# A change to a kernel

A Trainium2 kernel in raw Bass. Each change is traced through the code before it is run; then its result is given, and at the end why.

## The inputs

From the reference program:

~~~python
kernel_name = 'mk_xattn_ffn_d2_seqx_r4_6cc0a0'
~~~

The reference program's inputs, by name, type and shape:

~~~text
x: float32 [4, 512, 256]
ctx_768: float32 [4, 1024, 192]
L0_xattn_w_q: float32 [256, 1024]
L0_xattn_w_k: float32 [192, 1024]
L0_xattn_w_v: float32 [192, 1024]
L0_xattn_w_o: float32 [1024, 256]
L0_xattn_b_o: float32 [256]
L0_ffn_gate_weight: float32 [32, 256]
L0_ffn_e_score_correction_bias: float32 [32]
L0_ffn_experts_gate_up: float32 [32, 256, 256]
L0_ffn_experts_down: float32 [32, 256, 128]
L0_ffn_shared_gate_w: float32 [256, 256]
L0_ffn_shared_up_w: float32 [256, 256]
L0_ffn_shared_down_w: float32 [256, 256]
L1_xattn_Wq: float32 [256, 1024]
L1_xattn_Wk: float32 [192, 1024]
L1_xattn_Wv: float32 [192, 1024]
L1_xattn_Wo: float32 [1024, 256]
L1_xattn_bo: float32 [256]
L1_ffn_up: float32 [8, 512, 256]
L1_ffn_gate: float32 [8, 512, 256]
L1_ffn_down: float32 [8, 256, 512]
L1_ffn_router: float32 [8, 256]
L1_ffn_w_up_s: float32 [512, 256]
L1_ffn_w_gate_s: float32 [512, 256]
L1_ffn_w_down_s: float32 [256, 512]
~~~

## The kernel

This version passes the check below. Parts that the changes do not touch are left out, as marked.

~~~python
import concourse.bass as bass
from concourse import mybir
from contextlib import ExitStack
F32 = mybir.dt.float32
F32R = mybir.dt.float32r
I32 = mybir.dt.int32
ALU = mybir.AluOpType
ACT = mybir.ActivationFunctionType
AX = mybir.AxisListType
ds = bass.ds
P = 128
BATCH, SEQ, DIM = 4, 512, 256
SKV, CTXD = 1024, 192
HEADS, DH = 16, 64
TOK = BATCH * SEQ
NT = TOK // P
KD = DIM // P
HP = HEADS // 2
QT = SEQ // P
KVT = SKV // P
WCOL = (KD + 2) * P + DIM
VCOL = 4 * P
MCOL = 2 * KD * P + DIM
BANK = 512
BLK = TOK // BANK
# ... lines 26 to 31 left out
SORTED = LAYERS[1]
TILES = NT + SORTED["experts"] - 1
# ... lines 34 to 36 left out
ECOL = GATE_UP + SORTED["per"] * DIM
WIDE = DIM + 1
def build(nc, x, ctx_top, ctx_bot, layer_in, out):
# ... lines 40 to 42 left out
    with stack:
        def sb(where, name, shape, dt=F32):
            return where.enter_context(nc.sbuf_tensor(name, shape, dt))
        def sems(where, prefix, names):
            return {n: where.enter_context(nc.semaphore(f"{prefix}_{n}")) for n in names.split()}
        ident = sb(stack, "ident", [P, P])
        ones = sb(stack, "ones", [P, DH])
        xnT_hi = sb(stack, "xnT_hi", [P, KD, TOK], F32R)
        xnT_lo = sb(stack, "xnT_lo", [P, KD, TOK], F32R)
        xres = sb(stack, "xres", [P, NT, DIM])
        ctx_stage = sb(stack, "ctx_stage", [P, SKV])
        ctx_scope = stack.enter_context(scope())
        ctx_hi = sb(ctx_scope, "ctx_hi", [P, 2, SKV], F32R)
        ctx_lo = sb(ctx_scope, "ctx_lo", [P, 2, SKV], F32R)
        ctx_hl = sb(ctx_scope, "ctx_hl", [P, 2, SKV], F32R)
        first_chunk = ctx_stage[:, 0:MCOL]
        sorted_rows = ctx_stage[:, 0:2 * WIDE].rearrange("p (t d) -> p t d", d=WIDE)
        rt_stage = ctx_stage[:, MCOL:MCOL + KD * LAYERS[0]["experts"]]
# ... lines 61 to 70 stand in the diff
                                          "mt mrow mdma qk exp acc total inv pv norm ohi olo out added staged chi clo "
                                          "raw1 raw2 pad stat link var sqrt scale xn xn_even tr xhi xlo kept acc1")
        def attention_phase(tag, weights, value_weights, bias, xres, prefetch, source=None, again=False, keep=False, clear=()):
            with scope() as s:
                raw = sb(s, tag + "raw", [P, WCOL])
                raw_v = sb(s, tag + "raw_v", [P, VCOL])
                w_split = sb(s, tag + "w_split", [P, 2, 2, WCOL], F32R)
                wv = sb(s, tag + "wv", [P, 2, VCOL], F32R)
                k_st = sb(s, tag + "k_st", [P, 2, 2, SKV], F32R)
                k_hs = sb(s, tag + "k_hs", [P, 2, 2, SKV], F32R)
                q_hh = sb(s, tag + "q_hh", [P, 2, 2, SEQ], F32R)
                q_lm = sb(s, tag + "q_lm", [P, 2, 2, SEQ], F32R)
                v = sb(s, tag + "v", [P, 2, KVT, 2 * P])
                probs = sb(s, tag + "probs", [P, 2, KVT, SEQ])
                psums = sb(s, tag + "psums", [P, 2, SEQ])
                row_max = sb(s, tag + "row_max", [P, QT, 32 + 1])
                inv = sb(s, tag + "inv", [P, SEQ])
                o_split = sb(s, tag + "o_split", [P, 2, SEQ], F32R)
                bias_sb = sb(s, tag + "bias_sb", [P, DIM])
# ... lines 90 to 92 left out
                xn = sb(s, tag + "xn", [P, 2, DIM])
                sem = attention_sems | sems(s, tag, "x0 x1 id top bot chi0 clo0 clo1" if source is not None else "")
                flat = probs[:, :, :, :].rearrange("p h n q -> p (h n q)")
                bottom = flat[:, 4 * BANK:6 * BANK]
                xn_first = flat[:, 6 * BANK:8 * BANK].rearrange("p (t d) -> p t d", d=DIM)
                raw_of = {1: flat[:, 14 * BANK:14 * BANK + WCOL], 2: flat[:, 12 * BANK:12 * BANK + WCOL]}
                with nc.Block() as block:
                    O = bank(4)
                    SEGMENTS = BATCH * HP
# ... lines 102 to 105 left out
                    LAST = slice((QT - 1) * P, SEQ)
# ... lines 107 to 126 left out
                    def batches_of(b):
                        return [(c, n * QT) for n, c in enumerate((b + 1, b - 1)) if 0 <= c < BATCH and (n == 0 or c < BATCH - 1)]
                    GROUPS = {}
                    for b in range(BATCH):
                        for place, (c, column) in enumerate(batches_of(b)):
                            for half in range(2):
                                GROUPS[b * HP + 5 + 2 * place + half] = (2 * c + half, column + 2 * half)
# ... lines 134 to 153 left out
                    def prepares(i):
                        return i // HP * 2 + i % HP if i % HP < 2 and (i // HP < BATCH - 1 or again) else None
                    @block.sync
                    def _(sp):
# ... lines 158 to 174 left out
                        def load_weights(n):
                            if n > 2:
                                sp.wait_ge(sem["wlo"], n if n > 3 else 1)
                            sp.dma_start(raw_weights(n), weights[n % HP, :, :]).then_inc(sem[f"raw{n}" if n in raw_of else "raw"], 16)
# ... lines 179 to 188 left out
                        def segment(i):
                            keep_rows(i)
                            n = prepares(i)
                            if n is not None:
                                nb = (i // HP + 1) % BATCH
# ... lines 194 to 212 left out
                            if i + 2 == SEGMENTS:
                                sp.wait_ge(sem["clo"], 2 * (BATCH if again else BATCH - 1))
                                prefetch(sp)
                        if source is not None:
                            sp.dma_start(xres[:, 0:QT, :], source[:, 0:QT, :]).then_inc(sem["x0"], 16)
# ... lines 218 to 225 left out
                        if source is not None:
                            sp.dma_start(xres[:, QT:NT, :], source[:, QT:NT, :]).then_inc(sem["x1"], 16)
# ... lines 228 to 240 left out
                    def _(pool):
# ... lines 242 to 253 left out
                        def segment(i):
                            n = 0
                            heads = range(2 if i + 1 < SEGMENTS else 1)
                            for kv in range(1, KVT):
                                for h in heads:
# ... lines 259 to 262 left out
                                    nc.gpsimd.tensor_tensor(psums[:, h, :], a, probs[:, h, kv, :], ALU.add).then_inc(sem["acc"], 1)
# ... lines 264 to 267 left out
                            if n is not None:
                                part, hi, lo = ((slice(0, P), ctx_hi, ctx_lo), (slice(DH, P), ctx_hl, ctx_hl))[n % 2]
# ... lines 270 to 274 left out
                                nc.gpsimd.tensor_tensor(lo[part, par, :], ctx_stage[part, :], hi[part, par, :], ALU.subtract)\
# ... lines 276 to 297 left out
                                nc.gpsimd.memset(k_hs[DH:DH + 1, par, h, :].bitcast(F32), -1.0).then_inc(sem["one"], 1)
                        pool.wait_ge(sem["one"], 4)
# ... lines 300 to 304 left out
                    def _(act):
# ... lines 306 to 343 left out
                        def normalise(to, b, g, t, n):
                            act.wait_ge(sem["scale"], b + 2)
                            nc.scalar.activation(to, xres[:, 2 * g + t, :], ACT.Identity, bias=shift[:, n:n + 1], scale=rstd[:, n:n + 1])\
# ... lines 347 to 356 left out
                        def high_rows(n, g, place):
                            act.wait_ge(sem["tr"], n + 1)
                            nc.scalar.activation(xnT_hi[:, :, group_columns(g)], group_bank(place), ACT.Copy).then_inc(sem["xhi"], 1)
# ... lines 360 to 421 left out
                    def _(dve):
# ... lines 423 to 445 left out
                        def maximum(i, qt):
# ... lines 447 to 449 left out
                            nc.vector.reduce_max(row_max[:, qt, 0:33:32],
                                                 psum[:, 0:4 * BANK].rearrange("p (h k) -> p h k", h=2), axis=AX.X).then_inc(sem["max"], 1)
# ... lines 452 to 465 left out
                        def last_sums(kvs):
                            for kv in kvs:
# ... lines 468 to 471 left out
                                nc.vector.tensor_tensor(psums[:, 1, :], a, probs[:, 1, kv, :], ALU.add).then_inc(sem["acc1"], 1)
# ... lines 473 to 486 left out
                        def add_output(i):
                            for half in range(2):
                                t = i // HP * QT + 2 * half
                                rows = xres[:, t:t + 2, :].rearrange("p t d -> p (t d)")
# ... lines 491 to 494 left out
                                nc.vector.tensor_tensor(rows, bank_of_output(i, half), rows, ALU.add).then_inc(sem["added"], 1)
                        def statistics(b, step):
# ... lines 497 to 499 left out
                            for t in range(QT):
                                nc.vector.bn_stats(stats[:, column + t, :], xres[:, c * QT + t, :]).then_inc(sem["stat"], 1)
# ... lines 502 to 506 left out
                        def variance(b):
                            c = columns_of(b)
                            me, se, mo, so = (stats[:, c, i] for i in (1, 2, 4, 5))
                            nc.vector.tensor_tensor(total_of[:, c], me, mo, ALU.add).then_inc(sem["link"], 1)
                            nc.vector.tensor_tensor(var[:, c], se, so, ALU.add).then_inc(sem["link"], 1)
                            link(b, 3, nc.vector.tensor_tensor(dif[:, c], me, mo, ALU.subtract))
                            link(b, 4, nc.vector.scalar_tensor_tensor(dif[:, c], dif[:, c], DIM / 4.0, dif[:, c], ALU.mult, ALU.mult))
                            link(b, 5, nc.vector.tensor_tensor(var[:, c], var[:, c], dif[:, c], ALU.add))
                            nc.vector.tensor_scalar(var[:, c], var[:, c], 1.0 / DIM, EPS, ALU.mult, ALU.add).then_inc(sem["var"], 1)
# ... lines 516 to 523 left out
                        def outer_scales(b):
                            c = columns_of(b)
                            link(b, 9, nc.vector.tensor_scalar(dif[:, c], dif[:, c], -0.5, 1.5, ALU.mult, ALU.add))
# ... lines 527 to 529 left out
                        def low_rows(n, g, place):
                            dve.wait_ge(sem["xhi"], n + 1)
                            cols = group_columns(g)
                            nc.vector.tensor_tensor(xnT_lo[:, :, cols], group_bank(place), xnT_hi[:, :, cols], ALU.subtract)\
                                .then_inc(sem["xlo"], 1)
# ... lines 535 to 537 left out
                        def low_context(n):
                            dve.wait_ge(sem["chi0"], n + 1)
                            part, stage, hi, lo = ((slice(0, P), ctx_stage[:, :], ctx_hi, ctx_lo), (slice(DH, P), bottom, ctx_hl, ctx_hl))[n]
                            nc.vector.tensor_tensor(lo[part, 0, half_of(0)], stage[part, half_of(0)], hi[part, 0, half_of(0)], ALU.subtract)\
                                .then_inc(sem["clo0"], 1)
                        def add_bias(b):
# ... lines 544 to 548 left out
                            rows = xres[:, b * QT:(b + 1) * QT, :]
                            nc.vector.tensor_tensor(rows, rows, bias_sb[:, :].unsqueeze(1).broadcast_to([P, QT, DIM]), ALU.add)\
# ... lines 551 to 597 left out
                        for g in range(2):
                            nc.vector.tensor_scalar(xn_first[:, 2 * g, :], xres[:, 2 * g, :], rstd[:, 2 * g:2 * g + 1],
                                                    shift[:, 2 * g:2 * g + 1], ALU.mult, ALU.add).then_inc(sem["xn_even"], 1)
# ... lines 601 to 626 left out
                    def _(pe):
# ... lines 628 to 657 left out
                        def queries(i):
# ... lines 659 to 663 left out
                            if i % HP == 0:
                                pe.wait_ge(sem["xlo"], 2 if i == 0 else number(i - 2) + 1)
                            rows, par = slice(i // HP * SEQ, (i // HP + 1) * SEQ), (i + 1) % 2
# ... lines 667 to 763 left out
                        def output(i, half):
                            n = i + 3
                            if half == 0:
                                if i + 1 in GROUPS:
                                    pe.wait_ge(sem["xlo"], number(i + 1) + 1)
# ... lines 769 to 777 left out
                            for t in range(2):
                                rows = slice((2 * half + t) * P, (2 * half + t + 1) * P)
# ... lines 780 to 841 left out
                        pe.wait_ge(sem["one"], 4)
# ... lines 843 to 848 left out
        expert_sems = sems(stack, "e", "rt pad ready rhi rlo logits copied turned scores step bias const picked counted taken placed "
# ... lines 850 to 857 left out
        def expert_phase(tag, cfg, bias, packed, xres, dispatch=None, prefetch=(None, None), wipe=None, clear=(), ahead=None):
            E, per, G = cfg["experts"], cfg["per"], cfg["groups"]
            chunks = cfg["shared"] + (E * per if dispatch is None else 0)
            with scope() as s:
# ... lines 862 to 872 left out
                xn = sb(s, tag + "xn", [P, NT - TAIL, DIM]) if dispatch is None else dispatch[0][:, TAIL:NT, 0:DIM]
# ... lines 874 to 877 left out
                late = sb(s, tag + "late", [P, TILES * SORTED["experts"]])
# ... lines 879 to 884 left out
                if dispatch is not None:
                    rows, slot_of, expert_of = dispatch
                    index, slots, tile_expert = (sb(s, tag + n, [P, n_]) for n, n_ in
                                                 (("index", TILES), ("slots", NT), ("tile_expert", TILES)))
# ... lines 889 to 898 left out
                sent = [s.enter_context(nc.semaphore(f"{tag}sent{n}")) for n in range(NT)] if dispatch else []
# ... lines 900 to 903 left out
                with nc.Block() as block:
# ... lines 905 to 932 left out
                    def _(sp):
# ... lines 934 to 936 left out
                        if dispatch is not None:
                            sp.dma_start(rows[:, 0:TAIL, 0:DIM], normal[0:TAIL * P, :].rearrange("(t p) d -> p t d", p=P)).then_inc(sem["kept"], 16)
# ... lines 939 to 958 left out
                    def _(pool):
                        pool.sem_inc(sem["wlo"], 2)
                        for part in (rt_hi, rt_lo):
                            nc.gpsimd.memset(part.bitcast(F32), 0.0).then_inc(sem["pad"], 1)
                        if dispatch is not None:
                            nc.gpsimd.iota(rows[:, :, DIM], pattern=[[P, NT]], base=0, channel_multiplier=1,
                                           allow_small_or_imprecise_dtypes=True).then_inc(sem["token"], 1)
# ... lines 966 to 971 left out
                        if wipe is not None:
                            nc.gpsimd.memset(zeros[:, 0:DIM], 0.0).then_inc(sem["zero"], 1)
                            nc.gpsimd.iota(zeros[:, DIM:WIDE], pattern=[[0, 1]], base=TOK, channel_multiplier=1,
# ... lines 975 to 981 left out
                        for u in HELPED:
                            if u % BLK == 2 and u > BLK and u < SHARED_UNITS:
                                low_weights(*divmod(u // BLK + 1, 2))
                            pool.wait_ge(sem["hhi"], u + 1)
                            nc.gpsimd.tensor_tensor(hid_lo[:, u % 4, :], hid[:, u % 2, :], hid_hi[:, u % 4, :], ALU.subtract)\
                                .then_inc(sem["hlo"], 1)
# ... lines 988 to 992 left out
                        if dispatch is not None:
                            pool.wait_ge(sem["placed"], 1)
                            pool.wait_ge(sem["kept"], 16)
                            pool.wait_ge(sem["token"], 1)
                            for t in range(NT):
                                nc.gpsimd.indirect_dma_start(sorted_x, bass.IndirectOffsetOnAxis(ap=slot_of[:, t:t + 1], axis=0),
                                                             rows[:, t, :], None).then_inc(sent[t], 16)
# ... lines 1000 to 1003 left out
                    def _(act):
# ... lines 1005 to 1007 left out
                        def unit(j, u):
                            k = j * ROUND
                            if u % BLK == 2 and not (isinstance(j, int) and (j, u) in ((0, 2), (ROUNDS - 1, ROUND - 2))):
                                c = u // BLK + 1
                                act.wait_ge(sem["down"], k + BLK * c)
                                split(j, c)
                            act.wait_ge(sem["gu"], k + (u + 1))
                            act.wait_ge(sem["mul"], k + (u + 1))
                            nc.scalar.activation(act_g[:, u % 2, :], bank(u % 2), ACT.Silu).then_inc(sem["silu"], 1)
                            act.wait_ge(sem["mul"], k + (u + 3))
                            act.wait_ge(sem["down"], k + (u + 1))
                            nc.scalar.activation(hid_hi[:, u % 4, :], hid[:, u % 2, :], ACT.Copy).then_inc(sem["hhi"], 1)
# ... lines 1020 to 1022 left out
                        def normalise(g):
                            n = 2 * g + 1
                            act.wait_ge(sem["scale"], 1)
                            nc.scalar.activation(xn[:, n, :], xres[:, TAIL + n, :], ACT.Identity, bias=shift[:, n:n + 1],
                                                 scale=rstd[:, n:n + 1]).then_inc(sem["xn_odd"], 1)
                        def high_rows(g):
                            act.wait_ge(sem["tr"], g + 1)
                            nc.scalar.activation(xnT_hi[:, :, group_columns(g)], group_bank(g), ACT.Copy).then_inc(sem["xhi"], 1)
# ... lines 1031 to 1062 left out
                        if ahead is not None:
                            act.wait_ge(sem["placed"], 1)
                            act.wait_ge(sem["gu"], UNITS)
                            ahead[1](act)
                    @block.vector
                    def _(dve):
                        dve.sem_inc(sem["mul"], 2)
                        dve.sem_inc(sem["fma"], 4)
                        def add(j, u):
                            k = j * ROUND
                            dve.wait_ge(sem["down"], k + (u + 5))
                            dve.wait_ge(sem["fma"], k + (u + 1))
                            for n in range(TB):
                                t = (u % BLK) * TB + n
                                acc = xres[:, t, :]
                                last = nc.vector.scalar_tensor_tensor(
                                    acc, bank(4 + 2 * (u % 2) + n // 2)[:, (n % 2) * DIM:(n % 2 + 1) * DIM],
                                    weights_of[:, ds(j * (2 * NT) + ((u // BLK) * NT + t), 1)], acc, ALU.mult, ALU.add)
                            last.then_inc(sem["fma"], 1)
                        def unit(j, u):
                            k = j * ROUND
                            number = k + u if isinstance(j, int) else None
                            dve.wait_ge(sem["silu"], k + (u + 1))
                            if number is not None and number - 2 in HELPED:
                                dve.wait_ge(sem["hlo"], number - 1)
                            nc.vector.tensor_tensor(hid[:, u % 2, :], bank(2 + u % 2), act_g[:, u % 2, :], ALU.mult)\
                                .then_inc(sem["mul"], 1)
                            if number in STEPS:
                                next(choosing, None)
                            if u >= 2:
                                add(j, u - 2)
                            if number in HELPED:
                                return
                            if number == HELPED.stop:
                                dve.wait_ge(sem["hlo"], HELPED.stop)
                            dve.wait_ge(sem["hhi"], k + (u + 1))
                            nc.vector.tensor_tensor(hid_lo[:, u % 4, :], hid[:, u % 2, :], hid_hi[:, u % 4, :], ALU.subtract)\
                                .then_inc(sem["hlo"], 1)
# ... lines 1101 to 1110 left out
                        def pick(v, k, n, eq, gt, sel, start):
# ... lines 1112 to 1120 left out
                            link(nc.vector.reduce_sum(need[:, :], gt[:, :, :], axis=AX.X))
                            link(nc.vector.tensor_scalar(need[:, :], need[:, :], -1.0, float(k), ALU.mult, ALU.add))
                            yield
                            link(nc.vector.tensor_tensor_scan(flat(sel[:, :, :]), flat(start[:, :, :]), flat(eq[:, :, :]), 0.0,
                                                              ALU.mult, ALU.add))
                            link(nc.vector.tensor_tensor(sel[:, :, :], sel[:, :, :], wide(need[:, :], n), ALU.is_le))
                            link(nc.vector.tensor_tensor(eq[:, :, :], eq[:, :, :], sel[:, :, :], ALU.mult))
                            link(nc.vector.tensor_tensor(sel[:, :, :], gt[:, :, :], eq[:, :, :], ALU.add))
                        def sort_tokens():
# ... lines 1130 to 1132 left out
                            link(nc.vector.tensor_tensor_scan(tile_expert[:, :], index[:, :], index[:, :], 0.0, ALU.mult, ALU.add))
                            link(nc.vector.tensor_scalar(index[:, :], tile_expert[:, :], -1.0, None, ALU.add))
# ... lines 1135 to 1138 left out
                            link(nc.vector.tensor_tensor_scan(upto[:, :, :].rearrange("p e t -> p (e t)"),
                                                              over[:, :, :].rearrange("p e t -> p (e t)"),
                                                              held[:, :, :].rearrange("p e t -> p (e t)"), 0.0, ALU.mult, ALU.add))
# ... lines 1142 to 1144 left out
                            link(nc.vector.reduce_sum(tiles[:, :], over[:, :, :], axis=AX.X))
                            link(nc.vector.memset(need[:, 0:E], 1.0))
                            link(nc.vector.tensor_tensor_scan(end[:, :], need[:, 0:E], tiles[:, :], 0.0, ALU.mult, ALU.add))
                            yield
                            link(nc.vector.tensor_tensor(past[:, :, :], end[:, :].unsqueeze(1).broadcast_to([P, TILES, E]),
                                                         index[:, :].unsqueeze(2).broadcast_to([P, TILES, E]), ALU.is_le))
                            link(nc.vector.reduce_sum(tile_expert[:, :], past[:, :, :], axis=AX.X))
                            link(nc.vector.tensor_scalar(expert_of[:, :], tile_expert[:, :], E - 1.0, None, ALU.min))
# ... lines 1153 to 1156 left out
                            link(nc.vector.tensor_tensor(upto[:, :, :], upto[:, :, :],
                                                         tiles[:, :].unsqueeze(2).broadcast_to([P, E, NT]), ALU.add))
                            link(nc.vector.tensor_tensor(gt[:, :, :], gt[:, :, :],
                                                         upto[:, :, :].rearrange("p e t -> p t e"), ALU.add))
                            link(nc.vector.tensor_tensor(gt[:, :, :], gt[:, :, :], sel[:, :, :], ALU.mult))
                            link(nc.vector.reduce_sum(slots[:, :], gt[:, :, :], axis=AX.X))
                            nc.vector.tensor_copy(slot_of[:, :], slots[:, :]).then_inc(sem["placed"], 1)
                        def choose():
                            dve.wait_ge(sem["scores"], 1)
                            if G:
                                dve.wait_ge(sem["bias"], 16)
                                link(nc.vector.tensor_tensor(choice[:, :, :], scores[:, :, :],
                                                             bias_sb[:, :].unsqueeze(1).broadcast_to([P, NT, E]), ALU.add))
                                link(nc.vector.reduce_max(flat(gmax[:, :, :]), flat(choice[:, :, :])
                                                          .rearrange("p (g m) -> p g m", m=E // G), axis=AX.X))
# ... lines 1172 to 1180 left out
                                link(nc.vector.reduce_sum(need[:, :], sel[:, :, :], axis=AX.X))
                                yield
                                link(nc.vector.tensor_scalar(need[:, :], need[:, :], 1e-20, None, ALU.add))
# ... lines 1184 to 1202 left out
                        for n in range(NT - TAIL):
                            nc.vector.bn_stats(stats[:, n, :], xres[:, TAIL + n, :]).then_inc(sem["stat"], 1)
                        dve.wait_ge(sem["stat"], NT - TAIL)
                        me, se, mo, so = (stats[:, :, i] for i in (1, 2, 4, 5))
                        chain(nc.vector.tensor_tensor(total_of[:, :], me, mo, ALU.add))
                        chain(nc.vector.tensor_tensor(var[:, :], se, so, ALU.add))
                        chain(nc.vector.tensor_tensor(dif[:, :], me, mo, ALU.subtract))
                        chain(nc.vector.scalar_tensor_tensor(dif[:, :], dif[:, :], DIM / 4.0, dif[:, :], ALU.mult, ALU.mult))
                        chain(nc.vector.tensor_tensor(var[:, :], var[:, :], dif[:, :], ALU.add))
                        nc.vector.tensor_scalar(var[:, :], var[:, :], 1.0 / DIM, EPS, ALU.mult, ALU.add).then_inc(sem["var"], 1)
# ... lines 1213 to 1218 left out
                        chain(nc.vector.tensor_scalar(dif[:, :], dif[:, :], -0.5, 1.5, ALU.mult, ALU.add))
# ... lines 1220 to 1222 left out
                        for g in range(2):
                            n = 2 * g
                            nc.vector.tensor_scalar(xn[:, n, :], xres[:, TAIL + n, :], rstd[:, n:n + 1], shift[:, n:n + 1],
                                                    ALU.mult, ALU.add).then_inc(sem["xn_even"], 1)
                        for g in range(2):
                            dve.wait_ge(sem["xhi"], g + 1)
                            nc.vector.tensor_tensor(xnT_lo[:, :, group_columns(g)], group_bank(g), xnT_hi[:, :, group_columns(g)],
                                                    ALU.subtract).then_inc(sem["xlo"], 1)
# ... lines 1231 to 1237 left out
                        dve.wait_ge(sem["hlo"], HELPED.stop)
                        rest(dve, unit)
                        add(ROUNDS - 1, ROUND - 2)
                        add(ROUNDS - 1, ROUND - 1)
                    @block.tensor
                    def _(pe):
                        pe.sem_inc(sem["down"], 4)
                        def gate_up(j, u):
                            k, par = j * ROUND, (u // BLK) % 2
                            rows = slice((u % BLK) * BANK, (u % BLK + 1) * BANK)
                            if u % BLK == 0:
                                pe.wait_ge(sem["wlo"], j * 2 + (u // BLK + 3))
                            pe.wait_ge(sem["mul"], k + (u + 1))
                            for g in range(2):
                                n = 0
                                for kd in range(KD):
                                    w = slice((g * KD + kd) * P, (g * KD + kd + 1) * P)
                                    for a, m in ((w_hi, xnT_hi), (w_hi, xnT_lo), (w_lo, xnT_hi)):
                                        last = nc.tensor.matmul(bank(2 * g + u % 2), a[:, par, w], m[:, kd, rows],
                                                                start=n == 0, stop=n == 3 * KD - 1)
                                        n += 1
                            last.then_inc(sem["gu"], 1)
                        def down(j, u):
                            k, par = j * ROUND, (u // BLK) % 2
                            w = slice(2 * KD * P, MCOL)
                            pe.wait_ge(sem["hlo"], k + (u + 1))
                            pe.wait_ge(sem["fma"], k + (u + 3))
                            for n in range(TB):
                                dst = bank(4 + 2 * (u % 2) + n // 2)[:, (n % 2) * DIM:(n % 2 + 1) * DIM]
                                rows = slice(n * P, (n + 1) * P)
                                for m, (a, b) in enumerate(((hid_hi, w_hi), (hid_hi, w_lo), (hid_lo, w_hi))):
                                    last = nc.tensor.matmul(dst, a[:, u % 4, rows], b[:, par, w], start=m == 0, stop=m == 2)
                            last.then_inc(sem["down"], 1)
                        def unit(j, u):
                            gate_up(j, u)
                            if u >= 2:
                                down(j, u - 2)
                        def count():
                            pe.wait_ge(sem["const"], 2)
                            pe.wait_ge(sem["mul"], 2 + COUNTED)
# ... lines 1278 to 1280 left out
                            for part in (slice(0, DH), slice(DH, P)):
                                last = nc.tensor.matmul(bank(0)[part, NT * E:2 * NT * E], ones[:, :], picked, start=True, stop=True)
# ... lines 1283 to 1319 left out
                        pe.wait_ge(sem["xlo"], 2)
# ... lines 1321 to 1323 left out
                        down(0, 0)
                        pe.wait_ge(sem["scores"], 1)
                        down(0, 1)
                        unit(0, 4)
                        if dispatch is not None:
                            gate_up(0, COUNTED)
                            count()
                            down(0, COUNTED - 2)
                            pe.wait_ge(sem["taken"], 2)
                        first_round(pe, unit, COUNTED + (dispatch is not None))
# ... lines 1334 to 1343 stand in the diff
                token = sb(s, tag + "token", [P, TILES], I32)
                xsT_hi = sb(s, tag + "xsT_hi", [P, 2, KD * P], F32R)
                xsT_lo = sb(s, tag + "xsT_lo", [P, 2, KD * P], F32R)
                gated = sb(s, tag + "gated", [P, 2, HID])
                hid = sb(s, tag + "hid", [P, 2, HID])
                hidT_hi = sb(s, tag + "hidT_hi", [P, 2, HID], F32R)
                hidT_lo = sb(s, tag + "hidT_lo", [P, 2, HID], F32R)
                DOWN = per * DIM
                gu_hi, gu_lo = xnT_hi, xnT_lo
                down_hi = sb(s, tag + "down_hi", [P, 2, DOWN], F32R)
# ... lines 1354 to 1360 stand in the diff
                        return not isinstance(r, int) or 0 <= 2 * r + u < TILES
                    def final(r, u):
                        return isinstance(r, int) and 2 * r + u == TILES - 1
                    def run(eng, step):
                        for u in (-1, 0, 1, 2):
                            step(0, u)
                        with eng.Fori(0, LOOP) as r:
                            for u in (3, 4):
                                step(r, u)
                        for u in range(3, TILES + 3 - 2 * LOOP):
                            step(LOOP, u)
                    def expert(eng, r, u):
                        e = eng.value_load(expert_of[0:1, ds(r * 2 + u, 1)], min_val=0, max_val=SORTED["experts"] - 1)
                        return lambda cols: weights[:, ds(e, 1), cols].rearrange("p a c -> p (a c)")
                    DOWN_COLS = slice(GATE_UP, ECOL)
                    @block.sync
                    def _(sp):
                        def load(u):
# ... lines 1379 to 1397 stand in the diff
                            w = expert(nc.gpsimd, 0, u)
                            pool.wait_ge(sem["dhi"], u + 1)
                            nc.gpsimd.tensor_tensor(down_lo[:, u % 2, :], w(DOWN_COLS), down_hi[:, u % 2, :], ALU.subtract)\
                                .then_inc(sem["dlo"], 1)
# ... lines 1402 to 1417 stand in the diff
                    @block.scalar
                    def _(act):
                        def step(r, u):
                            k = r * 2
                            if there(r, u + 1):
                                par = (u + 1) % 2
                                act.wait_ge(sem["xt"], k + (u + 4))
                                act.wait_ge(sem["gu"], k + (u + 2))
                                nc.scalar.activation(xsT_hi[:, par, :], bank(5, KD * P), ACT.Copy).then_inc(sem["xhi"], 1)
                                w = expert(nc.scalar, r, u + 1) if u >= 0 else None
                                for cols in GATE_UP_HALVES if u >= 0 else ():
                                    nc.scalar.activation(gu_hi[:, par, cols], w(cols), ACT.Copy).then_inc(sem["ghi"], 1)
                            if there(r, u):
                                act.wait_ge(sem["gu"], k + (u + 3))
                                act.wait_ge(sem["mul"], k + (u + 1))
                                nc.scalar.activation(gated[:, u % 2, :], bank(u % 2), ACT.Silu).then_inc(sem["silu"], 1)
                            if there(r, u - 1):
                                par = (u - 1) % 2
                                w = expert(nc.scalar, r, u - 1)
                                act.wait_ge(sem["down"], k + u)
                                nc.scalar.activation(down_hi[:, par, :], w(DOWN_COLS), ACT.Copy).then_inc(sem["dhi"], 1)
                                act.wait_ge(sem["ht"], k + (u + 2))
                                nc.scalar.activation(hidT_hi[:, par, :], bank(4), ACT.Copy).then_inc(sem["hhi"], 1)
                        run(act, step)
                    @block.vector
                    def _(dve):
                        dve.sem_inc(sem["mul"], 2)
                        dve.sem_inc(sem["ycopy"], 2)
                        dve.sem_inc(sem["hlo"], 1)
                        def step(r, u):
                            k = r * 2
                            if there(r, u + 1):
                                par = (u + 1) % 2
                                dve.wait_ge(sem["xhi"], k + (u + 2))
                                nc.vector.tensor_tensor(xsT_lo[:, par, :], bank(5, KD * P), xsT_hi[:, par, :], ALU.subtract)\
                                    .then_inc(sem["xlo"], 1)
                                nc.vector.tensor_copy(token[:, ds(r * 2 + (u + 1), 1)], xs[:, par, DIM:WIDE]).then_inc(sem["token"], 1)
                                w = expert(nc.vector, r, u + 1) if u >= 0 else None
                                for n, cols in enumerate(GATE_UP_HALVES if u >= 0 else ()):
                                    dve.wait_ge(sem["ghi"], r * 4 + (2 * u + 3 + n))
                                    nc.vector.tensor_tensor(gu_lo[:, par, cols], w(cols), gu_hi[:, par, cols], ALU.subtract)\
                                        .then_inc(sem["glo"], 1)
                            if there(r, u):
                                dve.wait_ge(sem["silu"], k + (u + 1))
                                dve.wait_ge(sem["ht"], k + (u + 1))
                                nc.vector.tensor_tensor(hid[:, u % 2, :], bank(2 + u % 2), gated[:, u % 2, :], ALU.mult)\
                                    .then_inc(sem["mul"], 1)
                            if final(r, u - 1):
                                w = expert(nc.vector, r, u - 1)
                                dve.wait_ge(sem["dhi"], TILES)
                                nc.vector.tensor_tensor(down_lo[:, (u - 1) % 2, :], w(DOWN_COLS), down_hi[:, (u - 1) % 2, :],
                                                        ALU.subtract).then_inc(sem["dlo_last"], 1)
                            if there(r, u - 1):
                                par = (u - 1) % 2
                                dve.wait_ge(sem["hhi"], k + u)
                                nc.vector.tensor_tensor(hidT_lo[:, par, :], bank(4), hidT_hi[:, par, :], ALU.subtract)\
                                    .then_inc(sem["hlo"], 1)
                            if there(r, u - 2):
                                dve.wait_ge(sem["down"], k + (u + 1))
# ... lines 1477 to 1485 stand in the diff
                            pe.sem_inc(sem[n], 2)
                        def step(r, u):
                            k = r * 2
                            if there(r, u + 1):
                                pe.wait_ge(sem[f"xs{(u + 1) % 2}"], r * 16 + 16 * ((u + 1) // 2 + 1))
                                if there(r, u):
                                    pe.wait_ge(sem["xlo"], k + (u + 1))
                                for kd in range(KD):
                                    cols = slice(kd * P, (kd + 1) * P)
                                    last = nc.tensor.transpose(bank(5)[:, cols], xs[:, (u + 1) % 2, cols], ident[:, :])
                                last.then_inc(sem["xt"], 1)
                            if there(r, u):
                                par = u % 2
                                pe.wait_ge(sem["xlo"], k + (u + 1))
                                pe.wait_ge(sem["glo"], r * 4 + (2 * u + 2))
                                pe.wait_ge(sem["mul"], k + (u + 1))
                                for g in range(2):
                                    n = 0
                                    for kd in range(KD):
                                        part = slice(kd * P, (kd + 1) * P)
                                        cols = slice((g * KD + kd) * HID, (g * KD + kd + 1) * HID)
                                        for a, w in ((xsT_hi, gu_hi), (xsT_hi, gu_lo), (xsT_lo, gu_hi)):
                                            last = nc.tensor.matmul(bank(2 * g + par), a[:, par, part], w[:, par, cols],
                                                                    start=n == 0, stop=n == 3 * KD - 1)
                                            n += 1
                                last.then_inc(sem["gu"], 1)
                            if there(r, u - 1):
                                pe.wait_ge(sem["mul"], k + (u + 2))
                                pe.wait_ge(sem["hlo"], k + u)
# ... lines 1515 to 1517 left out
                                last.then_inc(sem["ht"], 1)
                            if there(r, u - 2):
                                par = u % 2
                                pe.wait_ge(sem["hlo"], k + u)
                                if final(r, u - 2):
                                    pe.wait_ge(sem["dlo_last"], 1)
                                else:
                                    pe.wait_ge(sem["dlo"], k + (u - 1))
                                pe.wait_ge(sem["ycopy"], k + (u - 1))
                                n = 0
                                for c in range(per):
                                    part, cols = slice(c * P, (c + 1) * P), slice(c * DIM, (c + 1) * DIM)
                                    for a, w in ((hidT_hi, down_hi), (hidT_hi, down_lo), (hidT_lo, down_hi)):
                                        last = nc.tensor.matmul(bank(6 + par, DIM), a[:, par, part], w[:, par, cols],
                                                                start=n == 0, stop=n == 3 * per - 1)
                                        n += 1
                                last.then_inc(sem["down"], 1)
# ... lines 1535 to 1537 left out
        attention_phase("L0a_", w["attention"], w["values"], w["out_bias"], xres, first_loads(cfg, w["router"], w["experts"]),
                        source=x_tiles, again=True)
        expert_phase("L0e_", cfg, w["router_bias"], w["experts"], xres, wipe=sorted_x, clear=attention_sems.values())
        w = layer_in[1]
        cfg = LAYERS[1]
        attention_phase("L1a_", w["attention"], w["values"], w["out_bias"], xres, first_loads(cfg, w["router"], w["experts"]),
                        keep=True, clear=expert_sems.values())
        ctx_scope.close()
        with scope() as s:
            place = sb(s, "L1slot_of", [P, NT], I32), sb(s, "L1expert_of", [P, TILES], I32)
            rows = sb(s, "L1rows", [P, NT, WIDE])
            weights = sb(s, "L1weights", [P, cfg["experts"], ECOL])
            loaded = [s.enter_context(nc.semaphore(f"L1loaded{n}")) for n in range(2)]
            parts = slice(0, 4), slice(4, cfg["experts"])
# ... lines 1552 to 1558 stand in the diff
            def first_high(act):
                for part in loaded:
                    act.wait_ge(part, 16)
                e = act.value_load(place[1][0:1, 0:1], min_val=0, max_val=SORTED["experts"] - 1)
                for cols in GATE_UP_HALVES:
                    nc.scalar.activation(xnT_hi[:, 0, cols], weights[:, ds(e, 1), cols].rearrange("p a c -> p (a c)"), ACT.Copy)\
                        .then_inc(sorted_sems["ghi"], 1)
            def first_low(pool):
                e = pool.value_load(place[1][0:1, 0:1], min_val=0, max_val=SORTED["experts"] - 1)
                for n, cols in enumerate(GATE_UP_HALVES):
                    pool.wait_ge(sorted_sems["ghi"], n + 1)
# ... lines 1570 to 1576 stand in the diff
    from concourse.bass_utils import run_bass_kernel_spmd
    a = {k: np.asarray(v) for k, v in inputs.items()}
    def pairs(wq, wk, wo):
        out = []
        for n in range(HP):
            k, q, o = (slice(hp % HP * P, (hp % HP + 1) * P) for hp in (n, n - 1, n - 3))
            cols = [wq[d * P:(d + 1) * P, q] for d in range(KD)]
            cols += [wk[:P, k], np.concatenate([wk[P:, k], wk[P:, k]], axis=0), wo[o]]
            out.append(np.concatenate(cols, axis=1))
        return np.ascontiguousarray(np.stack(out))
    def values(w):
        out = []
        for n in range(HP // 2):
            c = slice(n * 2 * P, (n + 1) * 2 * P)
            out.append(np.concatenate([w[:P, c], np.concatenate([w[P:, c], w[P:, c]], axis=0)], axis=1))
        return np.ascontiguousarray(np.stack(out))
    def chunk(gate, up, down):
        cols = [m[:, k * P:(k + 1) * P].T for m in (gate, up) for k in range(KD)]
        return np.concatenate(cols + [down.T], axis=1)
    def router(w):
        return np.ascontiguousarray(w.T.reshape(KD, P, w.shape[0]).transpose(1, 0, 2))
# ... lines 1598 to 1600 left out
    packed0 += [chunk(gu[:H], gu[H:], dn) for gu, dn in zip(a["L0_ffn_experts_gate_up"], a["L0_ffn_experts_down"])]
    packed1 = [chunk(a["L1_ffn_w_gate_s"][c * H:(c + 1) * H], a["L1_ffn_w_up_s"][c * H:(c + 1) * H],
                     a["L1_ffn_w_down_s"][:, c * H:(c + 1) * H]) for c in range(LAYERS[1]["shared"])]
    def sorted_expert(gate, up, down):
        cols = [m[:, k * P:(k + 1) * P].T for m in (gate, up) for k in range(KD)]
        return np.concatenate(cols + [down[:, c * P:(c + 1) * P].T for c in range(HID // P)], axis=1)
    ctxT = a["ctx_768"].reshape(BATCH * SKV, CTXD).T
    arrays = {
        "x": np.ascontiguousarray(a["x"].reshape(TOK, DIM)),
        "ctx_top": np.ascontiguousarray(ctxT[:P]),
        "ctx_bot": np.ascontiguousarray(np.concatenate([ctxT[P:], ctxT[P:]], axis=0)),
        "attention0": pairs(a["L0_xattn_w_q"], a["L0_xattn_w_k"], a["L0_xattn_w_o"]), "values0": values(a["L0_xattn_w_v"]),
        "out_bias0": np.ascontiguousarray(a["L0_xattn_b_o"]),
        "router0": router(a["L0_ffn_gate_weight"]), "router_bias0": np.ascontiguousarray(a["L0_ffn_e_score_correction_bias"]),
        "experts0": np.ascontiguousarray(np.stack(packed0)),
        "attention1": pairs(a["L1_xattn_Wq"], a["L1_xattn_Wk"], a["L1_xattn_Wo"]), "values1": values(a["L1_xattn_Wv"]),
        "out_bias1": np.ascontiguousarray(a["L1_xattn_bo"]),
        "router1": router(a["L1_ffn_router"]),
        "sorted1": np.ascontiguousarray(np.stack([sorted_expert(g, u, d) for g, u, d in
                                                  zip(a["L1_ffn_gate"], a["L1_ffn_up"], a["L1_ffn_down"])])),
        "experts1": np.ascontiguousarray(np.stack(packed1)),
# ... lines 1622 to 1629 stand in the diff
~~~

## The check

Each version is built for the chip and then run in the instruction-level simulator with its race detector on. The run must end, and the outputs must be finite and agree with the reference within bounds. A version can fail by a data race, a semaphore race, a deadlock, NaN or inf, wrong values, a read of memory that it has not written, or a refusal by the build. The simulator fills memory that was never written with NaN and refuses most reads of bytes that still belong to an earlier tile.

## Change 1, to the kernel above

~~~diff
--- before.py
+++ after.py
@@ -61,10 +61,9 @@
         spare = ctx_stage[:, MCOL + KD * LAYERS[0]["experts"]:]
         normal = nc.dram_tensor("normal", (TOK, DIM), F32, kind="Internal").ap()
         sorted_x = nc.dram_tensor("sorted_x", (TILES * P, WIDE), F32, kind="Internal").ap()
-        expert_out = nc.dram_tensor("expert_out", (TOK + P, DIM), F32, kind="Internal").ap()
         psum = stack.enter_context(nc.psum_tensor("psum", [P, 8 * BANK], F32))
         x_tiles = x.rearrange("(t p) d -> p t d", p=P)
-        out_tiles = out.rearrange("(t p) d -> p t d", p=P)
+        out_tiles = out[0:TOK, :].rearrange("(t p) d -> p t d", p=P)
         def bank(n, width=BANK):
             return psum[:, n * BANK:n * BANK + width]
         attention_sems = sems(stack, "a", "raw rawv bias biased whi wlo whiv wlov one kproj qproj vproj hi first_hi qhi klo qlo dup0 dup1 vc score max "
@@ -1334,10 +1333,9 @@
                         other_rounds(pe, unit)
                         down(ROUNDS - 1, ROUND - 2)
                         down(ROUNDS - 1, ROUND - 1)
-        def sorted_phase(tag, sem, weights, loaded, expert_of, rows, xres, store):
+        def sorted_phase(tag, sem, weights, loaded, expert_of, xres, store, out_rows):
             per = HID // P
             assert 2 * KD * HID == TOK and KD == 2
-            expert_tiles = expert_out[0:TOK, :].rearrange("(t p) d -> p t d", p=P)
             x_slots = sorted_x.rearrange("(t p) d -> t p d", p=P)
             xs = sorted_rows
             with scope() as s:
@@ -1354,7 +1352,6 @@
                 down_lo = sb(s, tag + "down_lo", [P, 2, DOWN], F32R)
                 y = sb(s, tag + "y", [P, 2, DIM])
                 OUTS = 4
-                back = [s.enter_context(nc.semaphore(f"{tag}back{n}")) for n in range(OUTS)]
                 LOOP = (TILES - 4) // 2
                 with nc.Block() as block:
                     def there(r, u):
@@ -1379,19 +1376,17 @@
                             sp.wait_ge(sem["xt"], u + 1)
                             sp.wait_ge(sem["token"], u - 1)
                             sp.dma_start(xs[:, u % 2, :], x_slots[u, :, :]).then_inc(sem[f"xs{u % 2}"], 16)
-                        for u in range(2, TILES):
+                        load(2)
+                        n = NT // OUTS
+                        sp.dma_start(out_rows[TOK:TOK + P, :], xres[:, 0, :]).then_inc(sem["out"], 16)
+                        for part in range(OUTS):
+                            sp.dma_start(store[:, part * n:(part + 1) * n, :], xres[:, part * n:(part + 1) * n, :])\
+                                .then_inc(sem["out"], 16)
+                        for u in range(3, TILES):
                             load(u)
-                        n = NT // OUTS
+                        sp.wait_ge(sem["out"], 16 * (OUTS + 1))
                         for par in range(2):
                             sp.wait_ge(sem[f"y{par}"], 16 * ((TILES + 1 - par) // 2))
-                        for part in range(OUTS):
-                            sp.dma_start(rows[:, part * n:(part + 1) * n, 0:DIM], expert_tiles[:, part * n:(part + 1) * n, :])\
-                                .then_inc(back[part], 16)
-                        for part in range(OUTS):
-                            sp.wait_ge(sem["sum"], n * (part + 1))
-                            sp.dma_start(store[:, part * n:(part + 1) * n, :], xres[:, part * n:(part + 1) * n, :])\
-                                .then_inc(sem["out"], 16)
-                        sp.wait_ge(sem["out"], 16 * OUTS)
                     @block.gpsimd
                     def _(pool):
                         def low_down(u):
@@ -1402,16 +1397,18 @@
                         def store_rows(u):
                             pool.wait_ge(sem["token"], u + 1)
                             pool.wait_ge(sem["ycopy"], 2 + u + 1)
-                            nc.gpsimd.indirect_dma_start(expert_out, bass.IndirectOffsetOnAxis(ap=token[:, u:u + 1], axis=0),
-                                                         y[:, u % 2, :], None).then_inc(sem[f"y{u % 2}"], 16)
+                            nc.gpsimd.indirect_dma_start(out_rows, bass.IndirectOffsetOnAxis(ap=token[:, u:u + 1], axis=0),
+                                                         y[:, u % 2, :], None, compute_op=ALU.add).then_inc(sem[f"y{u % 2}"], 16)
                         def free(u):
                             pool.wait_ge(sem[f"y{u % 2}"], 16 * (u // 2 + 1))
                             pool.sem_inc(sem["yfree"], 1)
                         pool.sem_inc(sem["yfree"], 2)
                         for u in range(1, TILES + 2):
+                            if u == 2:
+                                pool.wait_ge(sem["out"], 16 * (OUTS + 1))
                             if u < TILES:
                                 low_down(u - 1)
-                            if u >= 3:
+                            if 3 <= u <= TILES:
                                 free(u - 3)
                             if u >= 2:
                                 store_rows(u - 2)
@@ -1477,9 +1474,6 @@
                                 dve.wait_ge(sem["yfree"], k + (u - 1))
                                 nc.vector.tensor_copy(y[:, u % 2, :], bank(6 + u % 2, DIM)).then_inc(sem["ycopy"], 1)
                         run(dve, step)
-                        for t in range(NT):
-                            dve.wait_ge(back[t // (NT // OUTS)], 16)
-                            nc.vector.tensor_tensor(xres[:, t, :], xres[:, t, :], rows[:, t, 0:DIM], ALU.add).then_inc(sem["sum"], 1)
                     @block.tensor
                     def _(pe):
                         for n in ("xt", "gu", "ht", "down"):
@@ -1552,7 +1546,7 @@
             def load(n):
                 return lambda sp: sp.dma_start(weights[:, parts[n], :], w["sorted"][parts[n], :, :].rearrange("e p c -> p e c"))\
                     .then_inc(loaded[n], 16)
-            sorted_sems = sems(s, "L1s_", "xs0 xs1 xt xhi xlo ghi glo dhi dlo gu silu mul ht hhi hlo down dlo_last ycopy y0 y1 yfree token sum out")
+            sorted_sems = sems(s, "L1s_", "xs0 xs1 xt xhi xlo ghi glo dhi dlo gu silu mul ht hhi hlo down dlo_last ycopy y0 y1 yfree token out")
             def first_tiles(sp):
                 for u in range(2):
                     sp.dma_start(sorted_rows[:, u, :], sorted_x[u * P:(u + 1) * P, :]).then_inc(sorted_sems[f"xs{u}"], 16)
@@ -1570,7 +1564,7 @@
                     nc.gpsimd.tensor_tensor(xnT_lo[:, 0, cols], weights[:, ds(e, 1), cols].rearrange("p a c -> p (a c)"),
                                             xnT_hi[:, 0, cols], ALU.subtract).then_inc(sorted_sems["glo"], 1)
             expert_phase("L1e_", cfg, None, w["experts"], xres, (rows, *place), (load(0), load(1)), ahead=(first_tiles, first_high, first_low))
-            sorted_phase("L1s_", sorted_sems, weights, loaded, place[1], rows, xres, out_tiles)
+            sorted_phase("L1s_", sorted_sems, weights, loaded, place[1], xres, out_tiles, out)
 def kernel(**inputs):
     import numpy as np
     import concourse.bacc as bacc
@@ -1622,8 +1616,8 @@
     }
     nc = bacc.Bacc("TRN2", target_bir_lowering=False, num_devices=1)
     d = {n: nc.dram_tensor(f"in_{n}", v.shape, mybir.dt.from_np(v.dtype), kind="ExternalInput").ap() for n, v in arrays.items()}
-    out = nc.dram_tensor("out", (TOK, DIM), F32, kind="ExternalOutput").ap()
+    out = nc.dram_tensor("out", (TOK + P, DIM), F32, kind="ExternalOutput").ap()
     layers = [{n: d.get(f"{n}{i}") for n in ("attention", "values", "out_bias", "router", "router_bias", "experts", "sorted")} for i in range(2)]
     build(nc, d["x"], d["ctx_top"], d["ctx_bot"], layers, out)
     r = run_bass_kernel_spmd(nc, [{f"in_{n}": v for n, v in arrays.items()}], core_ids=[0])
-    return r.results[0]["out"].reshape(BATCH, SEQ, DIM)
+    return r.results[0]["out"][:TOK].reshape(BATCH, SEQ, DIM)
~~~

### Trace

1. The diff, hunk by hunk.
   - `expert_out` (DRAM) is deleted, and `out_tiles` becomes a view of `out[0:TOK, :]`.
   - `sorted_phase` loses `rows` and gains `out_rows`; `expert_tiles` goes.
   - The `back` semaphores go.
   - Sync: after `load(2)`, five DMAs write `out` from `xres` and increment `out`; the read-back and the `sum` waits go.
   - Pool: the scatter targets `out_rows` with `compute_op=ALU.add`. A wait on `out` is added at `u == 2`, and `free` is limited to `3 <= u <= TILES`.
   - Vector: the final additions over `rows` go, with their `back` waits and `sum` increments.
   - `sum` leaves the semaphore list, and the call passes `out`.
   - `out` grows to `TOK + P` rows, and the host returns `[:TOK]`.

2. Shapes. TOK = 2048, P = 128, NT = 16, DIM = 256, so `out` is (2176, 256). `out[0:TOK, :]` rearranges to [128, 16, 256]. With OUTS = 4, n = 4 and the slices are 0:4, 4:8, 8:12 and 12:16. The extra store writes `xres[:, 0, :]`, [128, 256], to rows 2048..2175. -style coverage aside, the five destinations are disjoint and together cover every row, so no row is left unwritten. The host drops the last 128 rows, so the copy of `xres` there is harmless and finite.

3. Is `xres` final when sync stores it? Its last writers are the `add(...)` calls of the vector stream in `expert_phase`, whose `with nc.Block()` precedes the one in `sorted_phase`. The only writes to `xres` printed in `sorted_phase` were the removed `tensor_tensor(xres[:, t, :], ...)`. Block exit is the same join on which `xnT_hi` and `weights` already depend. In the new block, `xres` is only read.

4. Can the new wait close a cycle? Sync's `load(2)` needs `xt` at 3 and `token` at 1. PE starts `xt` at 2 (`pe.sem_inc(sem[n], 2)`), so one transpose of the block gives 3. The vector's copy for tile 0 at step u = -1 gives `token` 1. Neither needs any work of Pool in this block. The five stores then wait for nothing, and `out` reaches 80. Pool's u = 1 runs `low_down(0)`, which waits for `dhi` at 1. Scalar produces that at its step 1 after `down`, which starts at 2, satisfies `down` >= 1. At u = 2 Pool waits for 80, which has no dependency back on Pool. No cycle.

5. Is `out` a sound semaphore? Five DMAs add 16 each, and both waits ask for 16 * 5 = 80, the total. The Trainium skill's DMA page says a partial value does not tell which bytes have landed, but the full sum can be met only when all five are complete. Pool's wait precedes `store_rows(0)`, so every plain store lands before the first accumulate.

6. Is the accumulating scatter legal? Accumulation during a DMA belongs to the GpSimd path, and this is `nc.gpsimd.indirect_dma_start`. Source `y` and destination are both F32, so there is no cast. `token` is I32, as before.

7. Are the indices unique within one DMA? Real tokens come from the iota over `rows[:, :, DIM]`. Padding comes from `iota(zeros[:, DIM:WIDE], pattern=[[0, 1]], base=TOK, channel_multiplier=1`, that is 2048 + p. One tile therefore names each padding row at most once if the wipe copies `zeros` partition by partition; the copy itself is left out. The former plain scatter relied on each token being in one tile, so each real row receives one addition. The maximum index is 2175, inside `out`.

8. Different tiles do share rows 2048..2175. Are those accumulates ordered? Take the Pool loop with T = TILES.
   - u = 2: `store_rows(0)`.
   - u = 3: `free(0)` waits for `y0` at 16, then `store_rows(1)` issues.
   - u = 4: `free(1)` waits for `y1` at 16, then `store_rows(2)` issues.
   - A middle trip, u = 10: `free(7)` waits for `y1` at 64, then `store_rows(8)`.
   - u = T: `free(T-3)`, then `store_rows(T-2)`.
   - u = T + 1: `3 <= u <= TILES` is false, so `free(T-2)` is skipped and `store_rows(T-1)` issues.

   Up to u = T, each accumulate waits for its predecessor to complete. The last does not.

9. Does another wait order T-2 before T-1? `store_rows(T-1)` waits for `token` at T and `ycopy` at T + 2. The vector's copy of tile T-1 has u = T + 1 and waits for `yfree` at T. `yfree` starts at 2 and the frees of tiles 0..T-3 add T-2, giving exactly T. So the vector does not deadlock, and its copy orders only DMA T-3 before the last store. Nothing in this chain mentions completion of DMA T-2. Sync's final waits on `y0` and `y1` cover both DMAs but come after both are issued.

10. Do those two DMAs name the same bytes? `TILES = NT + SORTED["experts"] - 1` is the worst-case tile count. Whenever fewer tiles are needed, the tail tiles hold only padding; with two spare tiles, both final scatters name all of 2048..2175. The actual counts are not printed, but partly filled tails also name padding rows. Does sharing the Pool queue settle it? The skill's DMA page says two DMAs through one queue are not ordered, and that an accumulate beside another access of the same bytes needs the earlier DMA's semaphore. The `expert_phase` loop of unwaited scatters into `sorted_x` is no counterexample, because its slots are distinct.

11. Effect on values. The shared rows are discarded and the padding contributions come from zeroed inputs, so a lost update would not change `[:TOK]`. Real rows are untouched by the second DMA of the pair. The `y` buffers of the two DMAs differ by parity. The fault, if reported, is a DRAM race and not wrong values.

12. Removed blocks: the `back` and `sum` increments go together with all their waits. `rows` has no remaining use in the printed lines of `sorted_phase`, and no printed line names `expert_out` any more.

13. Weighing. Shapes, initial writes, the `out` count and progress all close. The one open pair is `store_rows(T-2)` and `store_rows(T-1)`: both read-modify-write the padding rows, and the wait between them disappeared with the upper bound on `free`. It cannot disturb the returned rows, so the version passes only if the detector accepts same-queue scatters or the last tiles share no row. The forecast is a data race on the padding rows of `out`, with real doubt about whether it is detected.

Verdict before the run: it fails with a data race (chance of passing: 45 in 100).

### Result

The version failed with a data race.

~~~text
RaceCondition: Single-core race (core 0)
READ(out) without proper synchronization with prior op WRITE(out) that updates L1s__y1 to 176, but this READ only waited on L1s__y1 >= 160. Both are SDMA packets (numbered per (queue, engine) ring, over the whole run, in the order their producers registered them): prior is packet #37 on SWDGE queue 0 (qPoolDynamic) engine 0; current is packet #38 on SWDGE queue 0 (qPoolDynamic) engine 0: same ring (engine 0), but no packet from #37 up to (not including) #38 carries DMB, and a bit on the later packet itself orders nothing before it. Remedy: DMB on the earlier packet (or one between them) if the [cut]
Prior Instruction I-23179 :  PL DMACopy out=[dt.float32@out_set:[[256, 2176], [1, 256]]] in=[dt.float32@L1s_y_set+256:[[512, 128], [1, 256]], dt.int32@L1s_token_set+21:[[23, 128], [1, 1]], R[Pool_last_index_23177]] queue=qPoolDynamic mode=Copy oob_is_err=True cce_op=AluOpType.add single_packet=False ant_dge_precooked=False  update:S[L1s__y1]+=16
Current Instruction I-23184 :  PL DMACopy out=[dt.float32@out_set:[[256, 2176], [1, 256]]] in=[dt.float32@L1s_y_set:[[512, 128], [1, 256]], dt.int32@L1s_token_set+22:[[23, 128], [1, 1]], R[Pool_last_index_23182]] queue=qPoolDynamic mode=Copy oob_is_err=True cce_op=AluOpType.add single_packet=False ant_dge_precooked=False  update:S[L1s__y0]+=16
~~~

## Trying a fix

Step 8 found this fault: the prior DMA is `store_rows(21)`, which raises `y1` to 176, and the current one is `store_rows(22)`, which knows only the 160 of `free(19)`. The bound `u <= TILES`, with TILES = 23, skipped `free(21)`; restoring it waits for 176.

~~~diff
--- before.py
+++ after.py
@@ -1409,5 +1409,5 @@
                             if u < TILES:
                                 low_down(u - 1)
-                            if 3 <= u <= TILES:
+                            if u >= 3:
                                 free(u - 3)
                             if u >= 2:
~~~

At u = 24 `free(21)` now waits for `y1` at 176 before `store_rows(22)`, so every accumulate follows the completion of its predecessor. DMA 21 is already issued, so the wait cannot deadlock. The extra `yfree` increment follows those that the vector counts, as it did in the kernel that passed. The wait on `out` covers the plain stores. What remains is a fault in the padding rows or the left-out lines that this race hid. Chance of passing: 93 in 100.

The patched version passed the check.

The pass confirms that waiting for `free(21)` before `store_rows(22)` removes the reported race and that no second fault was hidden behind it in the checked run; the patched version was not run on a chip. The patch cures the fault. It gives up the overlap of the last two scatters and the change's bound on `free`, and keeps the accumulation into `out`.

## Why change 1 failed

The rule is in the message and on the Trainium skill's DMA page: a later DMA on one ring may read before an earlier one's write has landed, so an accumulate needs the earlier DMA's semaphore. Before the change, the condition `if u >= 3:` put that wait in front of the last scatter as well.

On a chip the overlap is real, but each token has one slot (`slots` is a sum over experts), so two tiles can share only rows 2048 to 2175. The host drops these with `[:TOK]`, so the returned rows would likely be unharmed (not run).

The trace in hindsight. Steps 8 and 9 decided it: the last trip skips `free(T-2)`, and `yfree` orders only up to tile T-3.

The counts of steps 4 and 9 hold: `load(2)` needs `xt` 3 and `token` 1; `out` reaches 80; in the failing version `yfree` reaches 2 + 21 = 23, the value the vector's copy of tile 22 needs. The patched version adds one more increment, ordered after those that the copy counts. One sentence of step 11 is too wide: the second DMA leaves the real rows of tile T-2 untouched, but it adds to any real rows of its own tile.

Steps 7, 10 and 11 rest on left-out lines for the padding rows and their zeros. The failing result settles the doubt in step 13 about same-queue scatters: the detector does not accept these two accumulating ones without the wait. The printed destination spans all 2176 rows, so it does not say which rows tiles 21 and 22 named.

To carry over. When a plain indirect scatter becomes an accumulating one into shared rows, run the issue loop to its last trip and check that every scatter is still ordered after the full completion count of each earlier DMA on rows that it may add to, whatever the queue.
